# A change to a kernel

A Trainium2 kernel in Tile for eight cores. Each change is traced through the code before it is run; then its result is given, and at the end why.

## The inputs

From the reference program:

~~~python
kernel_name = 'mk_adaln_d1_jaxref_r4_2e6611'
~~~

The reference program's inputs, by name, type and shape, before any split over the cores:

~~~text
L0_attn_x: bfloat16 [16, 512, 256]
L0_attn_qkv_w: bfloat16 [768, 256]
L0_attn_qkv_b: bfloat16 [768]
L0_attn_proj_w: bfloat16 [256, 256]
L0_attn_proj_b: bfloat16 [256]
L0_ffn_gate_kernel: bfloat16 [256, 16]
L0_ffn_gate_bias: bfloat16 [16]
L0_ffn_w_gate: bfloat16 [16, 256, 128]
L0_ffn_w_up: bfloat16 [16, 256, 128]
L0_ffn_w_down: bfloat16 [16, 128, 256]
L0_ffn_sw_gate: bfloat16 [256, 256]
L0_ffn_sw_up: bfloat16 [256, 256]
L0_ffn_sw_down: bfloat16 [256, 256]
L0_c: bfloat16 [16, 256]
L0_wmod: bfloat16 [256, 1536]
~~~

## The kernel

This version passes the check below.

~~~python
from collections import deque
import ml_dtypes
import numpy as np
import concourse.tile as tile
from concourse import bass, mybir
FP = mybir.dt.float32
BF = mybir.dt.bfloat16
AF = mybir.ActivationFunctionType
ALU = mybir.AluOpType
AX = mybir.AxisListType
C = 256
NB = 2
N = 512
H = 16
E = 16
Q = 256
EPS = 1e-5
CHUNKS = [(0, 0, 2), (0, 2, 2), (1, 0, 2), (1, 2, 2)]
REACH = 70.0
SLACK = 60.0
RATE = 2.3
WAIT = 2.5
BG = 4
def input_shard_spec():
    ax = ("core_a", "core_b", "hbm")
    return {"L0_attn_x": (ax, None, None), "L0_c": (ax, None)}
def _consts():
    p = np.arange(128)
    d = p % 16
    inv = 1.0 / (10000.0 ** ((d // 2) * 2 / 16.0))
    ang = np.arange(N)[None, :] * inv[:, None]
    cos = np.cos(ang)
    sin = np.sin(ang) * np.where(d % 2 == 0, -1.0, 1.0)[:, None]
    mask = np.stack([p % 32 < 16, p % 32 >= 16, p % 32 == 16, p % 32 == 0], 1).astype(np.float32)
    tri = np.zeros((4, 4), np.float32)
    for g in range(4):
        for j in range(4):
            tri[g, j] = 1.0 if j < g else 0.0
    tri = np.broadcast_to(tri.reshape(1, 16), (128, 16))
    tof = (p[:, None] % 16 // 8 == np.arange(2)[None, :]).astype(np.float32)
    off = (p % 8 + N).astype(np.float32)[:, None]
    z = np.zeros((128, 248))
    z[p, 120 + p // 16] = 1.0
    place = np.zeros((2, 128, 128))
    for kk in range(128):
        c, h = divmod(kk, 16)
        for o in range(2):
            place[o, kk, 16 * (h % 8) + c + 8 * o] = 1.0
    blk = p[:, None] // 16 == np.arange(8)[None, :]
    f32 = np.concatenate([mask, tri, tof, off], 1).astype(np.float32)
    bf = np.concatenate([cos, sin, np.eye(128), z, place[0], place[1], blk], 1).astype(ml_dtypes.bfloat16)
    return np.ascontiguousarray(f32), np.ascontiguousarray(bf)
class K:
    def __init__(self, tc, ins, outs):
        self.tc, self.nc, self.ins, self.outs = tc, tc.nc, ins, outs
    def load(self):
        nc, w, ins = self.nc, self.wp, self.ins
        f32c, bfc = _consts()
        cf = nc.inline_tensor(f32c, name="cf32")
        cb = nc.inline_tensor(bfc, name="cbf16")
        self.x = w.tile([128, NB, 4, C], BF, name="x")
        self.qw = self.sp.tile([128, 6, C], BF, name="qw")
        self.wm = self.sp.tile([128, 2, 1536], BF, name="wm")
        self.cb = w.tile([128, 2 * N + 640], BF, name="cbt")
        self.cf = w.tile([128, 23], FP, name="cft")
        self.c = self.sp.tile([2, C], BF, name="c")
        self.brow = self.sp.tile([10, 128], BF, name="brow")
        self.pw = self.sp.tile([128, 2, C], BF, name="pw")
        x = ins["L0_attn_x"]
        wm = ins["L0_wmod"].rearrange("(k p) n -> p k n", p=128)
        qw = ins["L0_attn_qkv_w"].rearrange("(t p) c -> p t c", p=128)
        warm = w.tile([128, 1], FP, name="warm")
        nc.vector.memset(warm[:], 0.0)
        nc.scalar.activation(warm[:], warm[:], AF.Exp)
        nc.sync.dma_start(out=self.x[:, 0], in_=x[0].rearrange("(t p) c -> p t c", p=128))
        nc.scalar.dma_start(out=self.c[:], in_=ins["L0_c"][:, :])
        nc.scalar.dma_start(out=self.cb[:, 2 * N:2 * N + 128], in_=cb[:, 2 * N:2 * N + 128])
        nc.sync.dma_start(out=self.wm[:, :, 0:512], in_=wm[:, :, 0:512])
        nc.scalar.dma_start(out=self.brow[0:6, :], in_=ins["L0_attn_qkv_b"].rearrange("(t p) -> t p", p=128))
        nc.sync.dma_start(out=self.qw[:], in_=qw)
        nc.scalar.dma_start(out=self.brow[6:8, :], in_=ins["L0_attn_proj_b"].rearrange("(t p) -> t p", p=128))
        nc.gpsimd.dma_start(out=self.cf[:], in_=cf[:, :])
        nc.gpsimd.dma_start(out=self.cb[:, 2 * N + 128:], in_=cb[:, 2 * N + 128:])
        nc.sync.dma_start(out=self.cb[:, 0:2 * N], in_=cb[:, 0:2 * N])
        nc.sync.dma_start(out=self.x[:, 1], in_=x[1].rearrange("(t p) c -> p t c", p=128))
        nc.sync.dma_start(out=self.wm[:, :, 512:1536], in_=wm[:, :, 512:1536])
        nc.sync.dma_start(out=self.pw[:], in_=ins["L0_attn_proj_w"].rearrange("(t p) c -> p t c", p=128))
        self.gk = w.tile([128, 2, E], BF, name="gk")
        nc.sync.dma_start(out=self.gk[:], in_=ins["L0_ffn_gate_kernel"].rearrange("(k p) e -> p k e", p=128))
        self.gbias = w.tile([128, E], BF, name="gbias")
        nc.sync.dma_start(out=self.gbias[:], in_=ins["L0_ffn_gate_bias"].rearrange("(o e) -> o e", o=1).to_broadcast([128, E]))
        self.wg = w.tile([128, 2, 18, 128], BF, name="wg")
        self.wu = w.tile([128, 2, 18, 128], BF, name="wu")
        self.wd = w.tile([128, 18, C], BF, name="wd")
        nc.sync.dma_start(out=self.wg[:, :, 16:18], in_=ins["L0_ffn_sw_gate"].rearrange("(k p) (s m) -> p k s m", p=128, s=2))
        nc.sync.dma_start(out=self.wu[:, :, 16:18], in_=ins["L0_ffn_sw_up"].rearrange("(k p) (s m) -> p k s m", p=128, s=2))
        nc.sync.dma_start(out=self.wd[:, 16:18], in_=ins["L0_ffn_sw_down"].rearrange("(s p) h -> p s h", p=128))
        for k in range(2):
            nc.sync.dma_start(out=self.wg[:, k, 0:16], in_=ins["L0_ffn_w_gate"][:, k * 128:(k + 1) * 128, :].rearrange("e p m -> p e m"))
            nc.sync.dma_start(out=self.wu[:, k, 0:16], in_=ins["L0_ffn_w_up"][:, k * 128:(k + 1) * 128, :].rearrange("e p m -> p e m"))
        nc.sync.dma_start(out=self.wd[:, 0:16], in_=ins["L0_ffn_w_down"].rearrange("e p h -> p e h"))
        self.cos = self.cb[:, 0:N]
        self.sin = self.cb[:, N:2 * N]
        self.ident = self.cb[:, 2 * N:2 * N + 128]
        self.par = self.cf[:, 0:2]
        self.one = self.cf[:, 2:4]
        self.tri = self.cf[:, 4:20]
        self.t_of = self.cf[:, 20:22]
        self.off = self.cf[:, 22:23]
        self.band = self.cb[:, 2 * N + 128:2 * N + 376]
        self.place = self.cb[:, 2 * N + 376:2 * N + 632].rearrange("p (o m) -> p o m", o=2)
        self.blk = self.cb[:, 2 * N + 632:2 * N + 640]
        self.half = w.tile([128, 4], FP, name="half")
        nc.vector.memset(self.half[:], -0.5)
    def psum(self, shape, dt, tag, name):
        tag = "gu" if tag == "m" else tag
        return self.pp.tile(shape, dt, name=name, tag=tag, bufs={"s": 4, "o": 1, "gu": 2, "y": 1}[tag])
    def modulation(self):
        nc, w = self.nc, self.wp
        th = self.sp.tile([2, C], FP, name="cth")
        cs = self.sp.tile([2, C], FP, name="cs")
        nc.scalar.activation(th[:], self.c[:], AF.Tanh, scale=0.5)
        nc.vector.scalar_tensor_tensor(th[:], th[:], 1.0, self.c[:], ALU.add, ALU.mult)
        nc.vector.tensor_scalar(cs[:], th[:], 0.5, None, ALU.mult)
        sp = self.sp.tile([2, 3, C], BF, name="csp")
        r = self.sp.tile([2, C], FP, name="csr")
        nc.vector.tensor_copy(sp[:, 0], cs[:])
        nc.vector.tensor_tensor(r[:], cs[:], sp[:, 0], ALU.subtract)
        nc.vector.tensor_copy(sp[:, 1], r[:])
        nc.vector.tensor_tensor(sp[:, 2], r[:], sp[:, 1], ALU.subtract)
        ps = self.psum([128, 2, 3, 2], BF, "m", "cT")
        for k in range(2):
            for s in range(3):
                nc.tensor.transpose(ps[:, k, s, :], sp[:, s, k * 128:(k + 1) * 128], self.ident[0:2, 0:2])
        cT = self.sp.tile([128, 2, 6], BF, name="cTs")
        nc.vector.tensor_copy(cT[:], ps[:].rearrange("p k s b -> p k (s b)"))
        self.mod = w.tile([128, 12, 2], FP, name="mod")
        for part, (lo, hi) in enumerate(((0, 4), (4, 12))):
            mp = self.psum([128, hi - lo, 6], FP, "m", "modp")
            for j in range(lo, hi):
                for k in range(2):
                    nc.tensor.matmul(mp[:, j - lo], lhsT=self.wm[:, k, j * 128:(j + 1) * 128], rhs=cT[:, k], start=(k == 0), stop=(k == 1))
            nc.vector.tensor_reduce(self.mod[:, lo:hi], mp[:].rearrange("p j (s b) -> p j b s", b=2), AX.X, ALU.add)
            if part == 0:
                nc.vector.tensor_scalar(self.mod[:, 2:4], self.mod[:, 2:4], 1.0, None, ALU.add)
        nc.vector.tensor_scalar(self.mod[:, 8:10], self.mod[:, 8:10], 1.0, None, ALU.add)
        self.gm = {}
        for nm, j in (("a", 4), ("b", 10)):
            sg = w.tile([128, 2, 2], FP, name="sg" + nm)
            ab = w.tile([128, 2, 2], FP, name="ab" + nm)
            g = w.tile([128, 2, 2], BF, name="g" + nm)
            m = self.mod[:, j:j + 2]
            nc.vector.tensor_scalar(sg[:], m, 0.0, 2.0, ALU.is_ge, ALU.mult)
            nc.vector.tensor_scalar(ab[:], m, -1.0, None, ALU.mult)
            nc.vector.tensor_tensor(ab[:], ab[:], m, ALU.max)
            nc.vector.tensor_scalar(ab[:], ab[:], 0.25, None, ALU.max)
            nc.vector.scalar_tensor_tensor(g[:], sg[:], -1.0, ab[:], ALU.add, ALU.mult)
            self.gm[nm] = g
    def bcast_gates(self):
        nc, w = self.nc, self.wp
        self.gbc = {}
        for nm in ("a", "b"):
            t = w.tile([128, NB, C], FP, name="gbc" + nm)
            for b in range(NB):
                ps = self.psum([128, C], FP, "m", "gbp")
                for k in range(2):
                    nc.tensor.matmul(ps[:, k * 128:(k + 1) * 128], lhsT=self.gm[nm][:, k, b:b + 1].to_broadcast([128, 128]), rhs=self.ident, start=(k == 0), stop=True, skip_group_check=True)
                nc.vector.tensor_copy(t[:, b], ps[:])
                yield
            self.gbc[nm] = t
        pwT = self.sp.tile([128, 2, C], BF, name="pwT")
        ps = self.psum([128, 2, C], BF, "m", "pwp")
        for t in range(2):
            for k in range(2):
                nc.tensor.transpose(ps[:, k, t * 128:(t + 1) * 128], self.pw[:, t, k * 128:(k + 1) * 128], self.ident)
        nc.vector.tensor_copy(pwT[:], ps[:])
        yield
        self.pwg = w.tile([128, NB, 2, C], BF, name="pwg")
        for b in range(NB):
            for k in range(2):
                nc.gpsimd.tensor_tensor(self.pwg[:, b, k], pwT[:, k], self.gbc["a"][:, b], ALU.mult)
        yield
        ps = self.psum([128, C], FP, "m", "pbp")
        for k in range(2):
            nc.tensor.matmul(ps[:], lhsT=self.bcol[:, 4 + k:5 + k].to_broadcast([128, 128]), rhs=pwT[:, k], start=(k == 0), stop=False, skip_group_check=True)
        for k in range(2):
            nc.tensor.matmul(ps[:, k * 128:(k + 1) * 128], lhsT=self.bcol[:, 6 + k:7 + k].to_broadcast([128, 128]), rhs=self.ident, start=False, stop=(k == 1), skip_group_check=True)
        self.xb = w.tile([128, NB, 4, C], FP, name="xb")
        bb = self.sp.tile([128, NB, C], FP, name="bb")
        for b in range(NB):
            nc.vector.tensor_tensor(bb[:, b], ps[:], self.gbc["a"][:, b], ALU.mult)
        yield
        for b in range(NB):
            for t in range(4):
                nc.gpsimd.tensor_tensor(self.xb[:, b, t], self.x[:, b, t], bb[:, b], ALU.add)
                yield
    def weights(self):
        nc, w = self.nc, self.wp
        bs = self.sp.tile([12, 128], BF, name="bsw")
        nc.vector.tensor_copy(bs[0:8], self.brow[0:8])
        ps = self.psum([128, 8], BF, "m", "bp")
        nc.tensor.transpose(ps[:], bs[0:8], self.ident[0:8, 0:8])
        self.bcol = w.tile([128, 8], BF, name="bcol")
        nc.vector.tensor_copy(self.bcol[:], ps[:])
        sw = self.sp.tile([4, 128], BF, name="bsw2")
        sv = sw[:].rearrange("a (i two) -> a i two", two=2)
        bv = self.brow[0:4].rearrange("a (i two) -> a i two", two=2)
        nc.vector.tensor_copy(sv[:, :, 0], bv[:, :, 1])
        nc.vector.tensor_copy(sv[:, :, 1], bv[:, :, 0])
        ps2 = self.psum([128, 4], BF, "m", "bp2")
        nc.tensor.transpose(ps2[:], sw[:], self.ident[0:4, 0:4])
        self.bq = w.tile([128, 2, 4], FP, name="bq")
        nc.vector.tensor_copy(self.bq[:, 0], ps[:, 0:4])
        nc.vector.tensor_copy(self.bq[:, 1], ps2[:])
        self.wT = self.sp.tile([128, 2, 768], BF, name="wT")
        self.wR = self.sp.tile([128, 2, 512], BF, name="wR")
        for k in range(2):
            p = self.psum([128, 768], BF, "s", "wtp")
            for t in range(6):
                nc.tensor.transpose(p[:, t * 128:(t + 1) * 128], self.qw[:, t, k * 128:(k + 1) * 128], self.ident)
            nc.vector.tensor_copy(self.wT[:, k], p[:])
            src = self.wT[:, k, 0:512].rearrange("p (i two) -> p i two", two=2)
            dst = self.wR[:, k].rearrange("p (i two) -> p i two", two=2)
            nc.scalar.copy(dst[:, :, 0], src[:, :, 1])
            nc.scalar.copy(dst[:, :, 1], src[:, :, 0])
        nc.gpsimd.tensor_scalar(self.wd[:, 16:18], self.wd[:, 16:18], 0.5, None, ALU.mult)
        self.gb5 = w.tile([128, E], FP, name="gb5")
        nc.vector.tensor_scalar(self.gb5[:], self.gbias[:], 0.5, None, ALU.add)
    def ln_tiles(self, src, n, tag):
        nc, r = self.nc, self.rp
        st = r.tile([128, n, 6], FP, name="st" + tag)
        mv = r.tile([128, n, 2], FP, name="mv" + tag)
        ve = r.tile([128, n], FP, name="ve" + tag)
        rs = r.tile([128, n], FP, name="rs" + tag)
        for i in range(n):
            nc.vector.bn_stats(st[:, i], src(i))
        for i in range(n):
            nc.vector.bn_aggr(mv[:, i], st[:, i])
        nc.vector.tensor_scalar(ve[:], mv[:, :, 1], EPS, None, ALU.add)
        nc.gpsimd.tensor_tensor(rs[:], ve[:], self.half[:, 0:n], ALU.pow)
        return mv, rs
    def norm1(self, b):
        nc, r = self.nc, self.rp
        mv, rs = self.ln_tiles(lambda i: self.x[:, b, i], 4, "1")
        xh = r.tile([128, 4, C], BF, name="xh")
        for i in range(4):
            nc.vector.tensor_scalar(xh[:, i], self.x[:, b, i], mv[:, i, 0:1], rs[:, i:i + 1], ALU.subtract, ALU.mult)
        return xh
    def qkv(self, b, xh, ramp):
        nc, r = self.nc, self.rp
        big = "s" if ramp else "gu"
        hT = r.tile([128, 2, N], BF, name="hT")
        for k in range(2):
            ps = self.psum([128, N], BF, big, "htp")
            for i in range(4):
                nc.tensor.transpose(ps[:, i * 128:(i + 1) * 128], xh[:, i, k * 128:(k + 1) * 128], self.ident)
            if ramp:
                nc.scalar.activation(hT[:, k], ps[:], AF.Identity, scale=self.mod[:, 2 + k, b:b + 1], bias=self.mod[:, k, b:b + 1])
            else:
                nc.vector.tensor_scalar(hT[:, k], ps[:], self.mod[:, 2 + k, b:b + 1], self.mod[:, k, b:b + 1], ALU.mult, ALU.add)
        yield
        kp, qp, kk = self.kp[b], self.qp[b], self.kk
        va = self.va[b]
        nc.gpsimd.memset(va[:, :, :, 16:17], 1.0)
        qc, sqq = {}, {}
        def rope(t, dst, comp, sq, is_k):
            pa = self.psum([128, N], FP, big, "qa")
            pb = self.psum([128, N], FP, big, "qb")
            for k in range(2):
                nc.tensor.matmul(pa[:], lhsT=self.wT[:, k, t * 128:(t + 1) * 128], rhs=hT[:, k], start=(k == 0), stop=(k == 1))
            for k in range(2):
                nc.tensor.matmul(pb[:], lhsT=self.wR[:, k, t * 128:(t + 1) * 128], rhs=hT[:, k], start=(k == 0), stop=(k == 1))
            t1 = r.tile([128, N], FP, name="t1")
            t2 = r.tile([128, N], FP, name="t2")
            nc.vector.scalar_tensor_tensor(t1[:], pa[:], self.bq[:, 0, t:t + 1], self.cos, ALU.add, ALU.mult)
            nc.vector.scalar_tensor_tensor(t2[:], pb[:], self.bq[:, 1, t:t + 1], self.sin, ALU.add, ALU.mult)
            yield
            nc.gpsimd.tensor_tensor(comp, t1[:], t2[:], ALU.add)
            if ramp:
                nc.scalar.activation(sq, comp, AF.Square)
            else:
                yield
                nc.gpsimd.tensor_tensor(sq, comp, comp, ALU.mult)
            for par in range(2):
                if not is_k:
                    nc.vector.tensor_scalar(dst[:, par, t % 2], comp, self.par[:, par:par + 1], None, ALU.mult)
                elif ramp:
                    nc.scalar.activation(dst[:, par, t % 2], comp, AF.Identity, scale=self.par[:, par:par + 1], bias=self.one[:, par:par + 1])
                else:
                    nc.vector.tensor_scalar(dst[:, par, t % 2], comp, self.par[:, par:par + 1], self.one[:, par:par + 1], ALU.mult, ALU.add)
            yield
        def values():
            for i2 in range(2):
                p = self.psum([128, 2, C], FP, big, "vp")
                for i in range(2):
                    for k in range(2):
                        nc.tensor.matmul(p[:, i], lhsT=hT[:, k, (i2 * 2 + i) * 128:(i2 * 2 + i + 1) * 128], rhs=self.wT[:, k, 512:768], start=(k == 0 and i == 0), stop=(k == 1), skip_group_check=True)
                src = p[:].rearrange("p i (h d) -> p i h d", d=16)
                if ramp:
                    nc.scalar.copy(va[:, i2 * 2:i2 * 2 + 2, :, 0:16], src)
                else:
                    nc.vector.tensor_copy(va[:, i2 * 2:i2 * 2 + 2, :, 0:16], src)
                yield
        for ts in ([0], [1]) if ramp else ([0, 1],):
            for t in ts:
                yield from rope(2 + t, kp, kk[:, 1 + 2 * t], kk[:, 4 * t], True)
            nk = self.psum([128, 64], FP, "m", "nk")
            for t in ts:
                sq8 = kk[:, 4 * t].rearrange("p (n c) -> p c n", c=8)
                for c in range(8):
                    z = 120 - 16 * c - 8 * t
                    nc.tensor.matmul(nk[:], lhsT=self.band[:, z:z + 128], rhs=sq8[:, c], start=(t == ts[0] and c == 0), stop=(t == ts[-1] and c == 7))
            top = r.tile([128, 8], FP, name="top")
            ix = r.tile([128, 8], mybir.dt.uint16, name="ix")
            nc.vector.max(top[:], nk[:])
            nc.vector.max_index(ix[:], top[:], nk[:])
            tb = r.tile([128, 1], BF, name="tb")
            nc.vector.tensor_copy(tb[:], top[:, 4:5])
            ixt = r.tile([128, 2, 4], BF, name="ixt")
            nc.vector.tensor_tensor(ixt[:], ix[:, 0:4].unsqueeze(1).to_broadcast([128, 2, 4]), self.t_of.unsqueeze(2).to_broadcast([128, 2, 4]), ALU.mult)
            yield
            ip = self.psum([128, 2, 2], FP, "m", "ip")
            ixv = ixt[:].rearrange("p t (c o) -> p t c o", o=2)
            for o in range(2):
                nc.tensor.matmul(ip[:], lhsT=self.place[:, o], rhs=ixv[:, :, :, o], start=(o == 0), stop=(o == 1))
            iu = r.tile([128, 2, 4], mybir.dt.uint16, name="iu")
            nc.vector.tensor_scalar(iu[:].rearrange("p t (a c) -> p t a c", a=2), ip[:].unsqueeze(2).to_broadcast([128, 2, 2, 2]), 8.0, self.off, ALU.mult, ALU.add)
            kr = self.psum([128, 128], FP, "m", "kr")
            nc.tensor.matmul(kr[:], lhsT=tb[:].to_broadcast([128, 128]), rhs=self.ident, start=True, stop=True)
            kn = r.tile([128, H], FP, name="kn")
            nc.vector.tensor_reduce(kn[:], kr[:].rearrange("p (c h) -> p h c", c=8), AX.X, ALU.max)
            kt = {}
            for t in ts:
                kt[t] = r.tile([128, 36], BF, name=f"kt{t}")
                nc.gpsimd.indirect_copy(kt[t][:], kk[:, 2 * t:2 * t + 3].rearrange("p a n -> p (a n)"), iu[:, t, 0:3], i_know_this_is_slow=True)
            yield
            for t in ts:
                qc[t] = r.tile([128, N], BF, name="qc")
                sqq[t] = r.tile([128, N], BF, name="sqq")
                yield from rope(t, qp, qc[t][:], sqq[t][:], False)
            kb = {}
            for t in ts:
                kb[t] = r.tile([128, 8, 32], BF, name="kb")
                nc.vector.tensor_tensor(kb[t][:], kt[t][:, 0:32].unsqueeze(1).to_broadcast([128, 8, 32]), self.blk.unsqueeze(2).to_broadcast([128, 8, 32]), ALU.mult)
            yield
            nt_ = len(ts)
            mc = r.tile([128, 4, 8 * nt_], BF, name="mc", padded_shape=[128, 4, H])
            for u, t in enumerate(ts):
                for i2 in range(2):
                    p = self.psum([128, 2, 256], FP, big, "tp")
                    for i in range(2):
                        q0 = (2 * i2 + i) * 128
                        nc.tensor.matmul(p[:, i], lhsT=qc[t][:, q0:q0 + 128], rhs=kb[t][:].rearrange("p h i -> p (h i)"), start=(i == 0), stop=True, skip_group_check=True)
                    nc.vector.tensor_reduce(mc[:, 2 * i2:2 * i2 + 2, 8 * u:8 * u + 8], p[:].rearrange("p q (h i) -> p q h i", i=32), AX.X, ALU.max, negate=True)
                    yield
            nq = self.psum([128, 4, 8 * nt_], FP, "m", "nq")
            for i in range(4):
                for u, t in enumerate(ts):
                    nc.tensor.matmul(nq[:, i, 8 * u:8 * u + 8], lhsT=sqq[t][:, i * 128:(i + 1) * 128], rhs=self.blk, start=(i == 0 and u == 0), stop=True, skip_group_check=True)
            shp = [128, 4, 8 * nt_]
            d1 = r.tile(shp, FP, name="d1", padded_shape=[128, 4, H])
            d2 = r.tile(shp, FP, name="d2", padded_shape=[128, 4, H])
            fl = r.tile([128, 1], FP, name="fl")
            flb = r.tile([128, 1], BF, name="flb")
            nc.vector.tensor_scalar(d1[:], mc[:], -1.0, (REACH + SLACK) * 4.0, ALU.mult, ALU.add)
            nc.vector.scalar_tensor_tensor(d1[:], d1[:], 0.0, d1[:], ALU.max, ALU.mult)
            nc.vector.tensor_tensor(d2[:], nq[:], kn[:, 8 * ts[0]:8 * ts[-1] + 8].unsqueeze(1).to_broadcast(shp), ALU.mult)
            nc.vector.tensor_tensor(d2[:], d2[:], d1[:], ALU.is_gt)
            nc.vector.tensor_reduce(fl[:], d2[:], AX.XY, ALU.max)
            nc.vector.tensor_copy(flb[:], fl[:])
            yield
            fp = self.psum([1, 1], FP, "m", "fp")
            nc.tensor.matmul(fp[:], lhsT=flb[:], rhs=self.onec[:], start=True, stop=True)
            fi = r.tile([1, 1], mybir.dt.int32, name="fi")
            nc.vector.tensor_copy(fi[:], fp[:])
            yield
            if not ramp:
                yield
            ET = mybir.EngineType
            unsafe = nc.values_load(fi[0:1, 0:1], engines=(ET.PE, ET.DVE), min_val=0, max_val=128)
            with self.tc.If(unsafe > 0, preferred_fallthrough_block=False):
                for i in range(4):
                    for u, t in enumerate(ts):
                        for h in range(8):
                            j, par = h // 2, h % 2
                            p = self.psum([128, N], FP, big, "mx")
                            nc.tensor.matmul(p[:], lhsT=qp[32 * j:32 * j + 32, par, t, i * 128:(i + 1) * 128], rhs=kp[32 * j:32 * j + 32, par, t], start=True, stop=True)
                            nc.vector.tensor_reduce(mc[:, i, 8 * u + h:8 * u + h + 1], p[:], AX.X, ALU.max, negate=True)
                nc.vector.tensor_scalar(mc[:], mc[:], SLACK * 4.0, None, ALU.add)
            mp = self.psum([8 * nt_, 4, 128], BF, "m", "mp")
            for i in range(4):
                nc.tensor.transpose(mp[:, i], mc[:, i], self.ident)
            mT = r.tile([8 * nt_, N], BF, name="mT", bufs=1, padded_shape=[16, N])
            nc.vector.tensor_scalar(mT[:], mp[:].rearrange("a i n -> a (i n)"), SLACK * -4.0, None, ALU.add)
            for u, t in enumerate(ts):
                for par in range(2):
                    nc.sync.dma_start(out=qp[(16 if par == 0 else 0)::32, par, t], in_=mT[8 * u + par:8 * u + 8:2])
            yield
            if ts[0] == 0:
                yield from values()
    def attn_ticks(self, ci):
        nc, r = self.nc, self.mp
        b, t0, nt = CHUNKS[ci]
        qn, q0 = nt * 128, t0 * 128
        kp, qp = self.kp[b], self.qp[b]
        kn = 4 // nt
        for t in range(2):
            for par in range(2):
                hs = [8 * t + 2 * j + par for j in range(4)]
                pts = [r.tile([128, 4, qn], BF, name="P", bufs=8, padded_shape=[128, 4, Q]) for _ in hs]
                for k0 in range(0, 4, kn):
                    ss = [self.psum([128, kn, qn], FP, "s", "S") for _ in hs]
                    for i in range(kn):
                        kt = k0 + i
                        for j in range(4):
                            nc.tensor.matmul(ss[j][:, i], lhsT=kp[32 * j:32 * j + 32, par, t, kt * 128:(kt + 1) * 128], rhs=qp[32 * j:32 * j + 32, par, t, q0:q0 + qn], start=(i == 0), stop=True, skip_group_check=True)
                    def ex(j, k0=k0, ss=ss):
                        nc.scalar.activation(pts[j][:, k0:k0 + kn], ss[j][:], AF.Exp, scale=0.25)
                    if k0 + kn == 4:
                        for j, h in enumerate(hs):
                            self.pvq.append((ci, h, pts[j], par == 1 and j == 3))
                    yield ex
    def pv(self):
        nc, r = self.nc, self.mp
        ci, h, pt, last = self.pvq.popleft()
        b, t0, nt = CHUNKS[ci]
        qn, k = nt * 128, h // 8
        va = self.va[b]
        if h % 8 == 0:
            self.O = self.om[:, 0:nt * 136].rearrange("p (i h d) -> p i h d", i=nt, h=8)
        O = self.O
        for i in range(nt):
            for kt in range(4):
                nc.tensor.matmul(O[:, i, h % 8], lhsT=pt[:, kt, i * 128:(i + 1) * 128], rhs=va[:, kt, h], start=(kt == 0), stop=(kt == 3), skip_group_check=True)
        if last:
            if k == 0:
                self.aT[ci] = self.cp.tile([128, 2, qn], BF, name="aT", padded_shape=[128, 2, Q])
            iv = r.tile([128, nt, 8], FP, name="iv")
            nc.vector.reciprocal(iv[:], O[:, :, :, 16])
            at = r.tile([128, nt, 8, 16], BF, name="at", padded_shape=[128, 2, 8, 16])
            nc.vector.tensor_tensor(at[:], O[:, :, :, 0:16], iv[:].unsqueeze(3).to_broadcast([128, nt, 8, 16]), ALU.mult)
            self.aux.append(self.turn(ci, k, at))
    def turn(self, ci, k, at):
        nc = self.nc
        nt = CHUNKS[ci][2]
        tp = self.om[:, 272:272 + nt * 64].bitcast(BF)
        for i in range(nt):
            nc.tensor.transpose(tp[:, i * 128:(i + 1) * 128], at[:, i].rearrange("p h d -> p (h d)"), self.ident)
        nc.vector.tensor_copy(self.aT[ci][:, k], tp)
        if k == 1:
            self.aux.append(self.head(ci))
        yield
    def head(self, ci):
        nc, r = self.nc, self.mp
        b, t0, nt = CHUNKS[ci]
        qn = nt * 128
        aT = self.aT[ci]
        x2 = self.cp.tile([128, nt, C], FP, name="x2")
        pp = self.psum([128, nt, C], FP, "m", "prj")
        for i in range(nt):
            for k in range(2):
                nc.tensor.matmul(pp[:, i], lhsT=aT[:, k, i * 128:(i + 1) * 128], rhs=self.pwg[:, b, k], start=(i == 0 and k == 0), stop=(k == 1), skip_group_check=True)
        nc.vector.tensor_tensor(x2[:], pp[:], self.xb[:, b, t0:t0 + nt], ALU.add)
        mv, rs = self.ln_tiles(lambda i: x2[:, i], nt, "2")
        yield
        xh = r.tile([128, nt, C], BF, name="xh2")
        for i in range(nt):
            nc.vector.tensor_scalar(xh[:, i], x2[:, i], mv[:, i, 0:1], rs[:, i:i + 1], ALU.subtract, ALU.mult)
        yield
        hT = self.cp.tile([128, 2, qn], BF, name="h2T")
        tp = self.psum([128, 2, qn], BF, "m", "h2p")
        for k in range(2):
            for i in range(nt):
                nc.tensor.transpose(tp[:, k, i * 128:(i + 1) * 128], xh[:, i, k * 128:(k + 1) * 128], self.ident)
        for k in range(2):
            nc.scalar.activation(hT[:, k], tp[:, k], AF.Identity, scale=self.mod[:, 8 + k, b:b + 1], bias=self.mod[:, 6 + k, b:b + 1])
        yield
        lg = self.om[:, 400:400 + nt * E].rearrange("p (i e) -> p i e", i=nt)
        for i in range(nt):
            for k in range(2):
                nc.tensor.matmul(lg[:, i], lhsT=hT[:, k, i * 128:(i + 1) * 128], rhs=self.gk[:, k], start=(i == 0 and k == 0), stop=(k == 1), skip_group_check=True)
        th = r.tile([128, nt, E], FP, name="th")
        nc.scalar.activation(th[:], lg, AF.Tanh, scale=0.5)
        self.hd[ci] = [x2, hT, None]
        ne = 2 // nt
        self.units.extend((ci, e) for e in [16] + ([17] if ne == 1 else []) + list(range(0, 16, ne)))
        yield
        sc = r.tile([128, nt, E], FP, name="sc")
        nc.vector.scalar_tensor_tensor(sc[:], th[:], 0.5, self.gb5[:].unsqueeze(1).to_broadcast([128, nt, E]), ALU.mult, ALU.add)
        s4 = sc[:].rearrange("p t (a c) -> p (t a) c", c=2)
        psum_ = r.tile([128, 8 * nt], FP, name="psm")
        pmax = r.tile([128, 8 * nt], FP, name="pmx")
        gs = r.tile([128, 4 * nt], FP, name="gs")
        g2 = r.tile([128, 4 * nt], FP, name="g2")
        nc.vector.tensor_tensor(psum_[:], s4[:, :, 0], s4[:, :, 1], ALU.add)
        nc.vector.tensor_tensor(pmax[:], s4[:, :, 0], s4[:, :, 1], ALU.max)
        pv = psum_[:].rearrange("p (g c) -> p g c", c=2)
        mvv = pmax[:].rearrange("p (g c) -> p g c", c=2)
        nc.vector.tensor_tensor(gs[:], pv[:, :, 0], pv[:, :, 1], ALU.max)
        nc.vector.tensor_tensor(g2[:], mvv[:, :, 0], mvv[:, :, 1], ALU.add)
        nc.vector.tensor_tensor(gs[:], gs[:], g2[:], ALU.max)
        yield
        gt = r.tile([128, nt, 4, 4], FP, name="gt")
        eq = r.tile([128, nt, 4, 4], FP, name="eq")
        rk = r.tile([128, nt, 4], FP, name="rk")
        g3 = gs[:].rearrange("p (t g) -> p t g", t=nt)
        gj = g3.unsqueeze(2).to_broadcast([128, nt, 4, 4])
        gg = g3.unsqueeze(3).to_broadcast([128, nt, 4, 4])
        nc.vector.tensor_tensor(gt[:], gj, gg, ALU.is_gt)
        nc.vector.tensor_tensor(eq[:], gj, gg, ALU.is_equal)
        nc.vector.tensor_tensor(eq[:].rearrange("p t g j -> p t (g j)"), eq[:].rearrange("p t g j -> p t (g j)"), self.tri.unsqueeze(1).to_broadcast([128, nt, 16]), ALU.mult)
        nc.vector.tensor_tensor(gt[:], gt[:], eq[:], ALU.add)
        nc.vector.tensor_reduce(rk[:], gt[:], AX.X, ALU.add)
        yield
        ms = r.tile([128, nt, E], FP, name="ms")
        nc.vector.scalar_tensor_tensor(ms[:].rearrange("p t (g c) -> p (t g) c", c=4), rk[:].rearrange("p t g -> p (t g)").unsqueeze(2).to_broadcast([128, 4 * nt, 4]), 1.5, sc[:].rearrange("p t (g c) -> p (t g) c", c=4), ALU.is_lt, ALU.mult)
        yield
        m8 = r.tile([128, nt, 8], FP, name="m8")
        mr = self.mr[:, 0:nt]
        rm = r.tile([128, nt, E], FP, name="rm")
        for i in range(nt):
            nc.vector.max(m8[:, i], ms[:, i])
        nc.vector.tensor_copy(mr[:, :, 0:4], m8[:, :, 0:4])
        for i in range(nt):
            nc.vector.match_replace(rm[:, i], mr[:, i], ms[:, i], 0.0)
        yield
        wt = r.tile([128, nt, E], FP, name="wt")
        ws = r.tile([128, nt], FP, name="ws")
        nc.vector.tensor_tensor(wt[:], ms[:], rm[:], ALU.subtract)
        nc.vector.tensor_reduce(ws[:], m8[:, :, 0:4], AX.X, ALU.add)
        nc.vector.tensor_scalar(ws[:], ws[:], 1e-20, 0.8, ALU.add, ALU.mult)
        nc.vector.reciprocal(ws[:], ws[:])
        wb = r.tile([128, nt, E], BF, name="wb")
        for i in range(nt):
            nc.vector.tensor_scalar(wb[:, i], wt[:, i], ws[:, i:i + 1], None, ALU.mult)
        yield
        wbc = self.cp.tile([128, E, qn], BF, name="wbc", padded_shape=[128, E, qn])
        wp = self.om[0:16, 272:272 + nt * 64].bitcast(BF).rearrange("a (i n) -> a i n", i=nt)
        for i in range(nt):
            nc.tensor.transpose(wp[:, i], wb[:, i], self.ident)
        wT = r.tile([16, qn], BF, name="wTb")
        nc.vector.tensor_copy(wT[:], wp.rearrange("a i n -> a (i n)"))
        wd = self.dp.tile([16, qn], BF, name="wdr")
        nc.sync.dma_start(out=wd[:], in_=wT[:])
        nc.sync.dma_start(out=wbc[:], in_=wd[:].unsqueeze(0).to_broadcast([128, E, qn]))
        self.hd[ci][2] = wbc
        self.ready[ci] = self.now + WAIT
        yield
    def unit(self):
        nc, r = self.nc, self.mp
        if self.units and len(self.pend) < 11:
            ci, e = self.units.popleft()
            b, t0, nt = CHUNKS[ci]
            qn, ne = nt * 128, 2 // nt
            hT = self.hd[ci][1]
            gu = self.psum([128, 2, ne, qn], FP, "gu", "gu")
            for j, wsrc in enumerate((self.wg, self.wu)):
                for v in range(ne):
                    for k in range(2):
                        nc.tensor.matmul(gu[:, j, v], lhsT=wsrc[:, k, e + v], rhs=hT[:, k], start=(j == 0 and v == 0 and k == 0), stop=(k == 1), skip_group_check=True)
            t = r.tile([128, ne, qn], BF, name="tg", bufs=3)
            nc.scalar.activation(t[:], gu[:, 0], AF.Tanh, scale=0.5)
            a = r.tile([128, ne, qn], BF, name="ag", bufs=3)
            nc.vector.scalar_tensor_tensor(a[:], t[:], 1.0, gu[:, 0], ALU.add, ALU.mult)
            c1 = r.tile([128, ne, qn], BF, name="c1", bufs=12)
            nc.vector.tensor_tensor(c1[:], a[:], gu[:, 1], ALU.mult)
            self.pend.append((ci, e, c1))
        if self.pend and (self.pend[0][1] >= 16 or self.ready.get(self.pend[0][0], 1e9) <= self.now):
            ci, e, c1 = self.pend.popleft()
            nt = CHUNKS[ci][2]
            ne = 2 // nt
            if e < 16:
                c2 = r.tile([128, ne, nt * 128], BF, name="c2", bufs=5)
                nc.gpsimd.tensor_tensor(c2[:], c1[:], self.hd[ci][2][:, e:e + ne], ALU.mult)
            else:
                c2 = c1
            self.dq.append((ci, e, c2))
        if self.dq and (len(self.dq) > 3 or not self.pend):
            self.down()
    def down(self):
        nc, r = self.nc, self.mp
        ci, e, cc = self.dq.popleft()
        b, t0, nt = CHUNKS[ci]
        ne = 2 // nt
        if e == 16:
            self.y = self.psum([128, nt, C], FP, "y", "y")
        y = self.y
        for v in range(ne):
            for i in range(nt):
                nc.tensor.matmul(y[:, i], lhsT=cc[:, v, i * 128:(i + 1) * 128], rhs=self.wd[:, e + v], start=(e == 16 and v == 0 and i == 0), stop=(e + v == 15), skip_group_check=True)
        if e + ne == 16:
            yg = r.tile([128, nt, C], FP, name="yg", bufs=1)
            nc.vector.tensor_tensor(yg[:], y[:], self.gbc["b"][:, b].unsqueeze(1).to_broadcast([128, nt, C]), ALU.mult)
            mine = self.cp.tile([128, nt, C], BF, name="mine", bufs=3, padded_shape=[128, 2, C])
            nc.vector.tensor_tensor(mine[:], yg[:], self.hd[ci][0][:], ALU.add)
            self.aux.append(self.emit(ci, mine))
    def emit(self, ci, mine):
        nc = self.nc
        b, t0, nt = CHUNKS[ci]
        yield
        cc, every = self.cc, self.every[ci]
        inc = cc.remote_dma_broadcast_einops(every[:], mine[:].rearrange("p i c -> p (i c)"), remote_sem=cc.sems[ci], repeat="R p f -> S R p f")
        cc.wait_inc(cc.sems[ci], inc, acquire=[every[:]])
        ov = self.outs[0].rearrange("(r b) (t p) c -> p r b t c", b=2, p=128)
        for i in range(nt):
            nc.sync.dma_start(out=ov[:, :, b, t0 + i].rearrange("p r c -> r p c"), in_=every[:, :, i * C:(i + 1) * C])
        yield
    def step(self):
        while self.aux:
            if next(self.aux[0], "end") == "end":
                self.aux.popleft()
                continue
            if len(self.aux) > 1:
                self.aux.rotate(-1)
            return
    def second(self):
        xh = self.norm1(1)
        yield
        yield from self.bcast_gates()
        yield from self.qkv(1, xh, False)
    def main(self):
        self.pvq, self.aux, self.units, self.pend, self.dq = deque(), deque(), deque(), deque(), deque()
        bg = self.second()
        acc = 0.0
        for ci, (b, _, nt) in enumerate(CHUNKS):
            if b == 1:
                drain(bg)
            per = 2 if nt == 2 else 4
            for ex in self.attn_ticks(ci):
                self.now += 1
                ex(0)
                ex(1)
                self.step()
                acc += RATE
                n = int(acc)
                acc -= n
                if n:
                    self.unit()
                self.pvs(per // 2)
                ex(2)
                self.step()
                ex(3)
                for _ in range(n - 1):
                    self.unit()
                self.pvs(per // 2)
                self.step()
                for _ in range(BG):
                    next(bg, None)
        while self.pvq or self.aux or self.units or self.pend or self.dq:
            self.now += 0.4
            self.pvs(2)
            self.step()
            self.step()
            self.unit()
    def pvs(self, n):
        for _ in range(n):
            if self.pvq:
                self.pv()
    def run(self):
        tc = self.tc
        ET = mybir.EngineType
        with (
            tc.tile_pool(name="wp", bufs=1) as self.wp,
            tc.tile_pool(name="sp", bufs=1) as self.sp,
            tc.tile_pool(name="pp", bufs=1, space=bass.MemoryType.PSUM) as self.pp,
            tc.tile_pool(name="dp", bufs=2, space=bass.MemoryType.DRAM) as self.dp,
            tc.tile_pool(name="rp", bufs=2) as self.rp,
            tc.tile_pool(name="cp", bufs=2) as self.cp,
            tc.tile_pool(name="mp", bufs=2) as self.mp,
        ):
            nc = self.nc
            self.aT, self.hd, self.ready, self.now = {}, {}, {}, 0.0
            self.load()
            self.onec = self.wp.tile([128, 1], BF, name="onec")
            nc.vector.memset(self.onec[:], 1.0)
            self.mr = self.wp.tile([128, 2, 8], FP, name="mr")
            nc.gpsimd.memset(self.mr[:], -3.0e38)
            self.kk = self.sp.tile([128, 5, N], BF, name="kk")
            nc.gpsimd.memset(self.kk[:, 2], 0.0)
            self.qp = [self.wp.tile([128, 2, 2, N], BF, name=f"qp{b}") for b in range(NB)]
            self.kp = [self.wp.tile([128, 2, 2, N], BF, name=f"kp{b}") for b in range(NB)]
            self.va = [self.wp.tile([128, 4, H, 17], BF, name=f"va{b}") for b in range(NB)]
            self.om = self.pp.tile([128, 512], FP, name="om", tag="o", bufs=1)
            xh = [self.norm1(0)]
            self.modulation()
            self.weights()
            drain(self.qkv(0, xh[0], True))
            self.every = [self.dp.tile([8, 128, nt * C], BF, name=f"every{i}", bufs=1) for i, (_, _, nt) in enumerate(CHUNKS)]
            with tc.collective(replica_groups=[list(range(8))], shared_outs=[e[:] for e in self.every], sems=len(CHUNKS)) as self.cc:
                with tc.manual_schedule(engines={ET.PE, ET.Activation, ET.DVE, ET.Pool}):
                    self.main()
def drain(g):
    for _ in g:
        pass
def kernel(tc, ins, outs):
    K(tc, ins, outs).run()
~~~

## The check

Each version is built for the chip and then run in the instruction-level simulator with its race detector on. The run must end, and the outputs must be finite and agree with the reference within bounds. A version can fail by a data race, a semaphore race, a deadlock, NaN or inf, wrong values, a read of memory that it has not written, or a refusal by the build. The simulator fills memory that was never written with NaN and refuses most reads of bytes that still belong to an earlier tile. Tile gives a tile its slot at its first write; tiles of one tag take their slots in the order in which the code first writes them, while other ready work may be reordered; a deadlock over slots is found when the kernel is built.

## Change 1, to the kernel above

~~~diff
--- before.py
+++ after.py
@@ -20,7 +20,7 @@
 SLACK = 60.0
 RATE = 2.3
 WAIT = 2.5
-BG = 4
+BG = 2
 def input_shard_spec():
     ax = ("core_a", "core_b", "hbm")
     return {"L0_attn_x": (ax, None, None), "L0_c": (ax, None)}
@@ -239,6 +239,21 @@
         nc.vector.tensor_scalar(ve[:], mv[:, :, 1], EPS, None, ALU.add)
         nc.gpsimd.tensor_tensor(rs[:], ve[:], self.half[:, 0:n], ALU.pow)
         return mv, rs
+    def ln_steps(self, src, n, tag):
+        nc, r = self.nc, self.rp
+        st = r.tile([128, n, 6], FP, name="st" + tag)
+        mv = r.tile([128, n, 2], FP, name="mv" + tag)
+        ve = r.tile([128, n], FP, name="ve" + tag)
+        rs = r.tile([128, n], FP, name="rs" + tag)
+        for i in range(n):
+            nc.vector.bn_stats(st[:, i], src(i))
+            yield
+        for i in range(n):
+            nc.vector.bn_aggr(mv[:, i], st[:, i])
+            yield
+        nc.vector.tensor_scalar(ve[:], mv[:, :, 1], EPS, None, ALU.add)
+        nc.gpsimd.tensor_tensor(rs[:], ve[:], self.half[:, 0:n], ALU.pow)
+        return mv, rs
     def norm1(self, b):
         nc, r = self.nc, self.rp
         mv, rs = self.ln_tiles(lambda i: self.x[:, b, i], 4, "1")
@@ -301,9 +316,15 @@
                 else:
                     nc.vector.tensor_copy(va[:, i2 * 2:i2 * 2 + 2, :, 0:16], src)
                 yield
-        for ts in ([0], [1]) if ramp else ([0, 1],):
+        self.values = values
+        def chain(ts):
             for t in ts:
                 yield from rope(2 + t, kp, kk[:, 1 + 2 * t], kk[:, 4 * t], True)
+            if ramp:
+                for t in ts:
+                    qc[t] = r.tile([128, N], BF, name="qc")
+                    sqq[t] = r.tile([128, N], BF, name="sqq")
+                    yield from rope(t, qp, qc[t][:], sqq[t][:], False)
             nk = self.psum([128, 64], FP, "m", "nk")
             for t in ts:
                 sq8 = kk[:, 4 * t].rearrange("p (n c) -> p c n", c=8)
@@ -334,10 +355,12 @@
                 kt[t] = r.tile([128, 36], BF, name=f"kt{t}")
                 nc.gpsimd.indirect_copy(kt[t][:], kk[:, 2 * t:2 * t + 3].rearrange("p a n -> p (a n)"), iu[:, t, 0:3], i_know_this_is_slow=True)
             yield
-            for t in ts:
-                qc[t] = r.tile([128, N], BF, name="qc")
-                sqq[t] = r.tile([128, N], BF, name="sqq")
-                yield from rope(t, qp, qc[t][:], sqq[t][:], False)
+            if not ramp:
+                for t in ts:
+                    qc[t] = r.tile([128, N], BF, name="qc")
+                    sqq[t] = r.tile([128, N], BF, name="sqq")
+                    yield from rope(t, qp, qc[t][:], sqq[t][:], False)
+            yield "gathered"
             kb = {}
             for t in ts:
                 kb[t] = r.tile([128, 8, 32], BF, name="kb")
@@ -374,8 +397,8 @@
             fi = r.tile([1, 1], mybir.dt.int32, name="fi")
             nc.vector.tensor_copy(fi[:], fp[:])
             yield
-            if not ramp:
-                yield
+            yield "flag"
+            yield
             ET = mybir.EngineType
             unsafe = nc.values_load(fi[0:1, 0:1], engines=(ET.PE, ET.DVE), min_val=0, max_val=128)
             with self.tc.If(unsafe > 0, preferred_fallthrough_block=False):
@@ -396,8 +419,7 @@
                 for par in range(2):
                     nc.sync.dma_start(out=qp[(16 if par == 0 else 0)::32, par, t], in_=mT[8 * u + par:8 * u + 8:2])
             yield
-            if ts[0] == 0:
-                yield from values()
+        self.chain = chain
     def attn_ticks(self, ci):
         nc, r = self.nc, self.mp
         b, t0, nt = CHUNKS[ci]
@@ -439,10 +461,13 @@
             nc.vector.reciprocal(iv[:], O[:, :, :, 16])
             at = r.tile([128, nt, 8, 16], BF, name="at", padded_shape=[128, 2, 8, 16])
             nc.vector.tensor_tensor(at[:], O[:, :, :, 0:16], iv[:].unsqueeze(3).to_broadcast([128, nt, 8, 16]), ALU.mult)
+            self.norm_at = self.slot
             self.aux.append(self.turn(ci, k, at))
     def turn(self, ci, k, at):
         nc = self.nc
         nt = CHUNKS[ci][2]
+        for _ in range(3):
+            yield
         tp = self.om[:, 272:272 + nt * 64].bitcast(BF)
         for i in range(nt):
             nc.tensor.transpose(tp[:, i * 128:(i + 1) * 128], at[:, i].rearrange("p h d -> p (h d)"), self.ident)
@@ -454,18 +479,28 @@
         nc, r = self.nc, self.mp
         b, t0, nt = CHUNKS[ci]
         qn = nt * 128
+        while self.done < ci - 1:
+            yield
         aT = self.aT[ci]
         x2 = self.cp.tile([128, nt, C], FP, name="x2")
+        yield
+        yield
         pp = self.psum([128, nt, C], FP, "m", "prj")
         for i in range(nt):
             for k in range(2):
                 nc.tensor.matmul(pp[:, i], lhsT=aT[:, k, i * 128:(i + 1) * 128], rhs=self.pwg[:, b, k], start=(i == 0 and k == 0), stop=(k == 1), skip_group_check=True)
         nc.vector.tensor_tensor(x2[:], pp[:], self.xb[:, b, t0:t0 + nt], ALU.add)
-        mv, rs = self.ln_tiles(lambda i: x2[:, i], nt, "2")
+        yield
+        mv, rs = yield from self.ln_steps(lambda i: x2[:, i], nt, "2")
+        yield
+        yield
         yield
         xh = r.tile([128, nt, C], BF, name="xh2")
         for i in range(nt):
             nc.vector.tensor_scalar(xh[:, i], x2[:, i], mv[:, i, 0:1], rs[:, i:i + 1], ALU.subtract, ALU.mult)
+            yield
+        yield
+        yield
         yield
         hT = self.cp.tile([128, 2, qn], BF, name="h2T")
         tp = self.psum([128, 2, qn], BF, "m", "h2p")
@@ -475,6 +510,8 @@
         for k in range(2):
             nc.scalar.activation(hT[:, k], tp[:, k], AF.Identity, scale=self.mod[:, 8 + k, b:b + 1], bias=self.mod[:, 6 + k, b:b + 1])
         yield
+        yield
+        yield
         lg = self.om[:, 400:400 + nt * E].rearrange("p (i e) -> p i e", i=nt)
         for i in range(nt):
             for k in range(2):
@@ -487,18 +524,24 @@
         yield
         sc = r.tile([128, nt, E], FP, name="sc")
         nc.vector.scalar_tensor_tensor(sc[:], th[:], 0.5, self.gb5[:].unsqueeze(1).to_broadcast([128, nt, E]), ALU.mult, ALU.add)
+        yield
         s4 = sc[:].rearrange("p t (a c) -> p (t a) c", c=2)
         psum_ = r.tile([128, 8 * nt], FP, name="psm")
         pmax = r.tile([128, 8 * nt], FP, name="pmx")
         gs = r.tile([128, 4 * nt], FP, name="gs")
         g2 = r.tile([128, 4 * nt], FP, name="g2")
         nc.vector.tensor_tensor(psum_[:], s4[:, :, 0], s4[:, :, 1], ALU.add)
+        yield
         nc.vector.tensor_tensor(pmax[:], s4[:, :, 0], s4[:, :, 1], ALU.max)
+        yield
         pv = psum_[:].rearrange("p (g c) -> p g c", c=2)
         mvv = pmax[:].rearrange("p (g c) -> p g c", c=2)
         nc.vector.tensor_tensor(gs[:], pv[:, :, 0], pv[:, :, 1], ALU.max)
+        yield
         nc.vector.tensor_tensor(g2[:], mvv[:, :, 0], mvv[:, :, 1], ALU.add)
+        yield
         nc.vector.tensor_tensor(gs[:], gs[:], g2[:], ALU.max)
+        yield
         yield
         gt = r.tile([128, nt, 4, 4], FP, name="gt")
         eq = r.tile([128, nt, 4, 4], FP, name="eq")
@@ -507,32 +550,49 @@
         gj = g3.unsqueeze(2).to_broadcast([128, nt, 4, 4])
         gg = g3.unsqueeze(3).to_broadcast([128, nt, 4, 4])
         nc.vector.tensor_tensor(gt[:], gj, gg, ALU.is_gt)
+        yield
         nc.vector.tensor_tensor(eq[:], gj, gg, ALU.is_equal)
+        yield
         nc.vector.tensor_tensor(eq[:].rearrange("p t g j -> p t (g j)"), eq[:].rearrange("p t g j -> p t (g j)"), self.tri.unsqueeze(1).to_broadcast([128, nt, 16]), ALU.mult)
+        yield
         nc.vector.tensor_tensor(gt[:], gt[:], eq[:], ALU.add)
+        yield
         nc.vector.tensor_reduce(rk[:], gt[:], AX.X, ALU.add)
+        yield
         yield
         ms = r.tile([128, nt, E], FP, name="ms")
         nc.vector.scalar_tensor_tensor(ms[:].rearrange("p t (g c) -> p (t g) c", c=4), rk[:].rearrange("p t g -> p (t g)").unsqueeze(2).to_broadcast([128, 4 * nt, 4]), 1.5, sc[:].rearrange("p t (g c) -> p (t g) c", c=4), ALU.is_lt, ALU.mult)
+        yield
         yield
         m8 = r.tile([128, nt, 8], FP, name="m8")
         mr = self.mr[:, 0:nt]
         rm = r.tile([128, nt, E], FP, name="rm")
         for i in range(nt):
             nc.vector.max(m8[:, i], ms[:, i])
+            yield
         nc.vector.tensor_copy(mr[:, :, 0:4], m8[:, :, 0:4])
+        yield
         for i in range(nt):
             nc.vector.match_replace(rm[:, i], mr[:, i], ms[:, i], 0.0)
+            yield
         yield
         wt = r.tile([128, nt, E], FP, name="wt")
         ws = r.tile([128, nt], FP, name="ws")
         nc.vector.tensor_tensor(wt[:], ms[:], rm[:], ALU.subtract)
+        yield
         nc.vector.tensor_reduce(ws[:], m8[:, :, 0:4], AX.X, ALU.add)
+        yield
         nc.vector.tensor_scalar(ws[:], ws[:], 1e-20, 0.8, ALU.add, ALU.mult)
+        yield
         nc.vector.reciprocal(ws[:], ws[:])
+        yield
         wb = r.tile([128, nt, E], BF, name="wb")
         for i in range(nt):
             nc.vector.tensor_scalar(wb[:, i], wt[:, i], ws[:, i:i + 1], None, ALU.mult)
+            yield
+        yield
+        yield
+        yield
         yield
         wbc = self.cp.tile([128, E, qn], BF, name="wbc", padded_shape=[128, E, qn])
         wp = self.om[0:16, 272:272 + nt * 64].bitcast(BF).rearrange("a (i n) -> a i n", i=nt)
@@ -540,6 +600,7 @@
             nc.tensor.transpose(wp[:, i], wb[:, i], self.ident)
         wT = r.tile([16, qn], BF, name="wTb")
         nc.vector.tensor_copy(wT[:], wp.rearrange("a i n -> a (i n)"))
+        yield
         wd = self.dp.tile([16, qn], BF, name="wdr")
         nc.sync.dma_start(out=wd[:], in_=wT[:])
         nc.sync.dma_start(out=wbc[:], in_=wd[:].unsqueeze(0).to_broadcast([128, E, qn]))
@@ -562,6 +623,8 @@
             nc.scalar.activation(t[:], gu[:, 0], AF.Tanh, scale=0.5)
             a = r.tile([128, ne, qn], BF, name="ag", bufs=3)
             nc.vector.scalar_tensor_tensor(a[:], t[:], 1.0, gu[:, 0], ALU.add, ALU.mult)
+            self.step()
+            self.step()
             c1 = r.tile([128, ne, qn], BF, name="c1", bufs=12)
             nc.vector.tensor_tensor(c1[:], a[:], gu[:, 1], ALU.mult)
             self.pend.append((ci, e, c1))
@@ -593,6 +656,7 @@
             nc.vector.tensor_tensor(yg[:], y[:], self.gbc["b"][:, b].unsqueeze(1).to_broadcast([128, nt, C]), ALU.mult)
             mine = self.cp.tile([128, nt, C], BF, name="mine", bufs=3, padded_shape=[128, 2, C])
             nc.vector.tensor_tensor(mine[:], yg[:], self.hd[ci][0][:], ALU.add)
+            self.done += 1
             self.aux.append(self.emit(ci, mine))
     def emit(self, ci, mine):
         nc = self.nc
@@ -614,35 +678,46 @@
                 self.aux.rotate(-1)
             return
     def second(self):
+        yield from self.first_chain
         xh = self.norm1(1)
         yield
         yield from self.bcast_gates()
         yield from self.qkv(1, xh, False)
+        yield from self.chain([0, 1])
+        yield from self.values()
     def main(self):
-        self.pvq, self.aux, self.units, self.pend, self.dq = deque(), deque(), deque(), deque(), deque()
         bg = self.second()
         acc = 0.0
         for ci, (b, _, nt) in enumerate(CHUNKS):
             if b == 1:
                 drain(bg)
             per = 2 if nt == 2 else 4
-            for ex in self.attn_ticks(ci):
+            for n_tick, ex in enumerate(self.attn_ticks(ci)):
+                if ci == 0 and n_tick >= (4 if nt == 2 else 2):
+                    drain(self.first_chain)
                 self.now += 1
                 ex(0)
                 ex(1)
-                self.step()
                 acc += RATE
                 n = int(acc)
                 acc -= n
-                if n:
+                n += len(self.units) > 16
+                if n and self.units:
                     self.unit()
+                else:
+                    self.step()
                 self.pvs(per // 2)
+                next(bg, None)
                 ex(2)
                 self.step()
+                self.step()
+                next(bg, None)
                 ex(3)
-                for _ in range(n - 1):
-                    self.unit()
+                if n > 1 and self.units:
+                    for _ in range(n - 1):
+                        self.unit()
                 self.pvs(per // 2)
+                self.step()
                 self.step()
                 for _ in range(BG):
                     next(bg, None)
@@ -651,10 +726,15 @@
             self.pvs(2)
             self.step()
             self.step()
+            self.step()
             self.unit()
     def pvs(self, n):
+        self.slot += 1
+        n += len(self.pvq) > 5
         for _ in range(n):
             if self.pvq:
+                if self.pvq[0][1] % 8 == 0 and self.slot - self.norm_at < 2:
+                    return
                 self.pv()
     def run(self):
         tc = self.tc
@@ -684,11 +764,22 @@
             xh = [self.norm1(0)]
             self.modulation()
             self.weights()
+            self.pvq, self.aux, self.units, self.pend, self.dq = deque(), deque(), deque(), deque(), deque()
+            self.slot, self.norm_at, self.done = 0, -9, 0
             drain(self.qkv(0, xh[0], True))
+            ch0, self.first_chain = self.chain([0]), self.chain([1])
+            to(ch0, "flag")
+            to(self.first_chain, "gathered")
+            drain(self.values())
+            drain(ch0)
             self.every = [self.dp.tile([8, 128, nt * C], BF, name=f"every{i}", bufs=1) for i, (_, _, nt) in enumerate(CHUNKS)]
             with tc.collective(replica_groups=[list(range(8))], shared_outs=[e[:] for e in self.every], sems=len(CHUNKS)) as self.cc:
                 with tc.manual_schedule(engines={ET.PE, ET.Activation, ET.DVE, ET.Pool}):
                     self.main()
+def to(g, mark):
+    for x in g:
+        if x == mark:
+            return
 def drain(g):
     for _ in g:
         pass
~~~

### Trace

1. Diff, in order.
 - `BG` goes from 4 to 2.
 - `ln_steps` is a yielding copy of `ln_tiles`.
 - `qkv` now builds `hT` and publishes `self.values` and `self.chain`. With `ramp`, the q ropes move ahead of `nk`. "gathered" and "flag" marks are added.
 - `turn` gets 3 leading yields (`om` 272:400). `head` gets a gate on `self.done` and many yields (`x2`, `prj`, `h2p`, `om` 400:432, `mr`, `wbc`).
 - `unit` calls `step()` twice while `gu` is live. `down` counts `done`.
 - `second` first finishes `first_chain`.
 - The tick loop of `main` calls `unit()` only under `self.units`. `pvs` may return early.
 - `run` drives chains 0 and 1.

2. Does the t=1 half of `qp[0]` receive its `mT` rows before attention reads it? `for n_tick, ex in enumerate(...)` issues a tick's S matmuls before the body runs, so `drain(self.first_chain)` at tick 4 would come too late by itself. After "gathered" the chain's resumptions are: kb, two `tp`, flags, `fi`, "flag", blank, then `values_load` with the If and the DMA. That is 8 resumptions. Each tick gives 1+1+BG = 4 calls of `next(bg, None)`, so the DMA is issued in tick 1, and t=1 is first read in tick 4. The drain then meets a finished generator, and `yield from` in `second` simply goes on. Closed.

3. Chain tiles in `rp` have two buffers, `mT` one. `ch0` at "flag" holds `mc` and `fi`; chain 1 up to "gathered" takes the second `qc`, `sqq`, `top` and so on. Chain 0 is drained before chain 1 allocates `kb`, `mc` or `mT`. `va` is filled by `drain(self.values())` before attention, and for b=1 `second` ends with `self.values()`, which by then is batch 1's closure. Both `tp` tiles of tag "s" in tick 0 come after `ex(0)` and later, so a freed S slot is ahead of them in program order. Nothing fails here.

4. Can the three-yield `turn` let k=1 finish before k=0? `step` serves `aux` in rotation and appends new entries at the end, so k=0 is always served at least as often as k=1. `head` is appended only by k=1, after both halves of `aT`. Holds.

5. `self.mr` is one buffer, and now a yield parts `tensor_copy(mr...)` from `match_replace`. Another head would have to be within about three resumptions. Heads are created about 8 ticks apart, and the `done` gate allows at most two alive. Nothing here shows such a coincidence.

6. `step()` inside `unit`, with `gu` live in one of two slots: `prj` or `h2p` takes the other. `h2p` is PE and ACT only, so it cannot hold back `c1` on DVE. Two `prj` in the same unit would need two heads in step. Not seen.

7. `c1` has `bufs=12`. How many can be live? `pend` may hold 11, and `c2 = c1` for e of 16 or 17 keeps two more in `dq`, so 13 is conceivable. `down` runs only on `len(self.dq) > 3 or not self.pend`. For chunk 0, e=16 is appended, popped, `pend` is empty and `down` runs at once; the same holds for e=17. Then e=0..10 fill `pend` to 11, which are 11 slots. Chunk 0 is safe.

8. How long until `ready`? Counting resumptions of `head` with nt=2: `prj` is 3, statistics 4 to 8, `xh` 11 and 12, `h2T` 16, `lg` with `units.extend` 19, `sc` 20, `ms` 33, `match_replace` 38 and 39, `wb` 45 and 46, transposes 51, `self.ready[ci]` 52. So 33 resumptions lie between the units appearing and `ready` being set. A tick with 2 or 3 unit calls makes 4 to 6 steps inside `unit` plus 4 outside, about 8 to 10, so about 4 ticks. `now + 2.5` adds 3 more. At 2.3 calls a tick, with one extra while `len(self.units) > 16`, about 15 calls pass before any e<16 may be popped. Chunk 0 therefore reaches `pend` = 11 after 13 calls and stalls.

9. After `ready[0]`, the first call pops one (10 left); later calls add one and pop one, so `pend` stays near 10 until the 18 units are used up. Previously `if n: self.unit()` kept draining. Now `if n and self.units:` stops the calls in the tick loop once `units` is empty, apart from perhaps one extra call inside `range(n - 1)`. About 10 chunk-0 entries remain in `pend`, with 3 in `dq`, when chunk 1's first unit is taken. `head(1)` itself is not gated (`done < 0` is false).

10. Chunk 1 with p=10 left in `pend`:
 - Call 1 adds 16 and pops (0,6). Call 10 adds e=7 and pops (0,15).
 - Call 11 adds e=8, pops 16, and `down` takes (0,13).
 - Call 12 adds e=9, pops 17, and `down` takes (0,14). Now `dq` = [(0,15), 16, 17], length 3.
 - Live `c1`: 16, 17 and e=0..9, all 12 slots.
 - Call 13: `pend` is 10, below 11, so it writes `c1` for e=10, the thirteenth. It needs a free slot; that of e=16 is released only by the PE matmuls of `down` for 16, which the code writes later.

11. Does later work free it without DVE? `down` for (0,15) comes first in `dq`; it writes `yg` and `mine` on DVE, after `c1`(e=10). `down` for 16 opens a new `y`, tag "y" with one buffer, whose slot needs `yg` to have read the old `y`. So the slot of e=16 waits on `down`(16), which waits on `yg`, which stands behind `c1`(10) on DVE. The block is under `tc.manual_schedule` with PE, Activation, DVE and Pool, so the written order applies; the Trainium skill describes VectorE's queue as strict FIFO. That is a cycle if `c1`(10) can take no other slot.

12. Is it sensitive to the leftover count? With p=9 or 8, 16 and 17 enter `dq` one or two calls earlier, but (1,0) is not ready by call 13 (step 8: about 15 calls). So `dq` rests at [(0,15), 16, 17] while `pend` fills to e=0..10, and call 13 again asks for a thirteenth `c1`. The same `y` cycle follows, on the same condition. If chunk 1 were ready at call 13 with p=10, `down`(16) would still come only in call 14. The remaining doubt is the exact tick count and how strictly the manual schedule keeps DVE order.

13. Weighing: chain order, `aT`, `mr` and `gu` show no fault. The likely slot cycle on `c1` and `y` follows from longer waits before `ready` together with unit calls that stop when `units` is empty. It is met when slots are assigned at build, ahead of any numeric comparison. The forecast is a deadlock.

Verdict before the run: it deadlocks (chance of passing: 13 in 100).

### Result

The version passed the check.

## Why change 1 passed

A near version deadlocked:

~~~text
concourse.bass_interp.DeadlockException: Deadlock detected!
Tile x2_2545 (needed by I-2576, InstTensorTensor from kernel.py::490) is waiting for a slot of tag 'x2' (without tag= or offset=, a tile's tag is its name) of pool 'cp' (bufs=2); all of that tag's slots are held by x2_1259, x2_2002.
Tile gu_2610 (needed by I-2611, InstMatmult from kernel.py::619) is waiting for a slot of tag 'gu' (without tag= or offset=, a tile's tag is its name) of pool 'pp' (bufs=2); all of that tag's slots are held by gu_2562, prj_2571.
If the tiles on a line above must be live at the same time, raise bufs= for their tag or give some of them another tag.
[cut]
~~~

From that version to this one:

~~~diff
--- before.py
+++ after.py
@@ -480,4 +480,6 @@
         b, t0, nt = CHUNKS[ci]
         qn = nt * 128
+        while self.done < ci - 1:
+            yield
         aT = self.aT[ci]
         x2 = self.cp.tile([128, nt, C], FP, name="x2")
@@ -655,4 +657,5 @@
             mine = self.cp.tile([128, nt, C], BF, name="mine", bufs=3, padded_shape=[128, 2, C])
             nc.vector.tensor_tensor(mine[:], yg[:], self.hd[ci][0][:], ALU.add)
+            self.done += 1
             self.aux.append(self.emit(ci, mine))
     def emit(self, ci, mine):
@@ -699,4 +702,5 @@
                 n = int(acc)
                 acc -= n
+                n += len(self.units) > 16
                 if n and self.units:
                     self.unit()
@@ -762,5 +766,5 @@
             self.weights()
             self.pvq, self.aux, self.units, self.pend, self.dq = deque(), deque(), deque(), deque(), deque()
-            self.slot, self.norm_at = 0, -9
+            self.slot, self.norm_at, self.done = 0, -9, 0
             drain(self.qkv(0, xh[0], True))
             ch0, self.first_chain = self.chain([0]), self.chain([1])
~~~

The message names tag `x2` of pool `cp` first, which has two slots. A chunk's `x2` is written at the head's start, and its last reader is `nc.vector.tensor_tensor(mine[:], yg[:], self.hd[ci][0][:], ALU.add)`, in that chunk's final `down`. That final `down` can be put off while later chunks reach their heads.

The near version shows the result. `x2_2545`, likely chunk 2's, finds both slots held by `x2_1259` and `x2_2002`, likely chunks 0 and 1. Its writer is an InstTensorTensor, the add from `pp`. In the written DVE order that add stands ahead of the older holder's `mine`, the first add that can free a slot. `prj_2571` waits for the same add and keeps one `gu` slot, and `gu_2562` keeps the other, so `gu_2610` cannot start either.

`while self.done < ci - 1:` followed by `yield` removes this. Head 2 writes no `x2` until `self.done += 1` has followed chunk 0's `mine`; head 3 waits for two. The gate cannot hang the builder, since `step` rotates `aux` and the closing loop calls `unit()` unconditionally. The slot rule is stated by the message, the order by the code.

`n += len(self.units) > 16` also differs; whether the gate alone suffices was not run.

On a chip. No chip run of this version is shown, and a pass in the simulator leaves that open.

The trace in hindsight. The false link is the assumption in steps 10 to 12 that `c1`(10) can take no other slot than that of e=16. The ledger of step 10 holds, but here a thirteenth `c1` while (1,16) and (1,17) sit in `dq` closes no cycle on DVE: `c1` of (1,0) is read only by the Pool multiply into `c2`, head 1's `wT` copy is written before call 13, and the written order holds only within each engine. The counts themselves came from estimates: "about 15 calls" was worked out for head 0 and reused for chunk 1.

The code allows other counts. The loop `for _ in range(n - 1):` tests `self.units` only on entry, so one call may pop with `units` empty and leave p = 9. With p = 9 and `ready[1]` reached by call 12, that call releases (1,0) and call 13 finds a slot. A tick-by-tick count settles only whether a thirteenth `c1` is asked for. Step 12 admitted the doubt, yet the forecast was 13. The passing build shows that no such cycle closes.

No step tested the slots of `x2`. Step 5 quoted the `done` gate only for `mr`, and step 6 did not ask what releases `prj`.

To carry over. When a change delays the last reader of a two-slot tile under a manual schedule, find the line that holds back the third writer. Before forecasting a slot deadlock from pacing, count the calls tick by tick for each chunk instead of carrying one estimate over.
